# A change to a kernel

A Trainium2 kernel in Tile for eight cores. Each change is traced through the code before it is run; then its result is given, and at the end why.

## The inputs

From the reference program:

~~~python
kernel_name = 'mk_adaln_d1_jaxref_r4_1663d6'
~~~

The reference program's inputs, by name, type and shape, before any split over the cores:

~~~text
L0_attn_hidden_states: bfloat16 [2, 2048, 512]
L0_attn_in_proj_w: bfloat16 [2048, 512]
L0_attn_conv_w: bfloat16 [1024, 1, 4]
L0_attn_conv_b: bfloat16 [1024]
L0_attn_x_proj_w: bfloat16 [160, 1024]
L0_attn_dt_proj_w: bfloat16 [1024, 128]
L0_attn_dt_proj_b: bfloat16 [1024]
L0_attn_A_log: bfloat16 [1024, 16]
L0_attn_D: bfloat16 [1024]
L0_attn_out_proj_w: bfloat16 [512, 1024]
L0_ffn_factors: bfloat16 [8, 512, 512]
L0_ffn_bias: bfloat16 [512]
L0_c: bfloat16 [2, 512]
L0_wmod: bfloat16 [512, 3072]
~~~

## The kernel

This version passes the check below. Lines that stand in the diff are not repeated here, as marked.

~~~python
# ... lines 1 to 3 stand in the diff
from concourse.kernels.custom_comms.mesh import (
    tile_mesh_allgather_device,
    tile_mesh_alltoall_device,
)
BF = mybir.dt.bfloat16
# ... lines 9 to 23 stand in the diff
        "L0_attn_A_log": (W8, None),
        "L0_attn_D": (W8,),
        "L0_attn_out_proj_w": (None, W8),
        "L0_ffn_factors": (None, W8, None),
        "L0_wmod": (None, W8),
    }
def kernel(tc, ins, outs):
# ... lines 31 to 83 stand in the diff
        nc.scalar.dma_start(out=dtb[:], in_=ins["L0_attn_dt_proj_b"][:].rearrange("(p o) -> p o", o=1))
        alog = const.tile([P, NST], BF, name="alog")
# ... lines 86 to 106 stand in the diff
        modp = psm.tile([P, 3, 2], F32, name="modp", tag="mm")
        for j in range(3):
            for k in range(4):
                nc.tensor.matmul(modp[:, j, :], lhsT=wmod[:, k, j * P:(j + 1) * P],
                                 rhs=csil[:, k::4], start=(k == 0), stop=(k == 3))
# ... lines 112 to 133 stand in the diff
        m = const.tile([P, 24], F32, name="m")
        nc.vector.scalar_tensor_tensor(out=m[:], in0=mv3[:, :, 1], scalar=tab[:, 1:2], in1=mtmp[:], op0=ALU.mult, op1=ALU.add)
        ca1 = const.tile([P, 4], F32, name="ca1")
        nc.vector.tensor_scalar(out=ca1[:], in0=m[:, 4:8], scalar1=1.0, scalar2=None, op0=ALU.add)
# ... lines 138 to 301 stand in the diff
                nc.vector.tensor_scalar(out=sg[:], in0=m[:, c0:c0 + 4], scalar1=0.0, scalar2=2.0, op0=ALU.is_ge, op1=ALU.mult)
                ab = const.tile([P, 4], F32, name=nm + "a")
                nc.scalar.activation(ab[:], m[:, c0:c0 + 4], AF.Abs)
                nc.vector.tensor_scalar(out=ab[:], in0=ab[:], scalar1=0.25, scalar2=None, op0=ALU.max)
                gv = const.tile([P, 4], F32, name=nm + "v")
                nc.vector.scalar_tensor_tensor(out=gv[:], in0=sg[:], scalar=-1.0, in1=ab[:], op0=ALU.add, op1=ALU.mult)
                rp = psm.tile([P, 512], F32, name="rp", tag="mm")
                for k in range(4):
                    dg = work.tile([P, P], F32, name="dg")
                    nc.vector.tensor_scalar(out=dg[:], in0=identf[:], scalar1=gv[:, k:k + 1], scalar2=None, op0=ALU.mult)
                    nc.tensor.matmul(rp[:, k * P:(k + 1) * P], lhsT=ones[:], rhs=dg[:], start=True, stop=True)
# ... lines 313 to 365 stand in the diff
~~~

## The check

Each version is built for the chip and then run in the instruction-level simulator with its race detector on. The run must end, and the outputs must be finite and agree with the reference within bounds. A version can fail by a data race, a semaphore race, a deadlock, NaN or inf, wrong values, a read of memory that it has not written, or a refusal by the build. The simulator fills memory that was never written with NaN and refuses most reads of bytes that still belong to an earlier tile. Tile gives a tile its slot at its first write; tiles of one tag take their slots in the order in which the code first writes them, while other ready work may be reordered; a deadlock over slots is found when the kernel is built.

## Change 1, to the kernel above

~~~diff
--- before.py
+++ after.py
@@ -1,3 +1,4 @@
+from contextlib import ExitStack
 import numpy as np
 import concourse.bass as bass
 from concourse import mybir
@@ -9,15 +10,18 @@
 F32 = mybir.dt.float32
 AF = mybir.ActivationFunctionType
 ALU = mybir.AluOpType
+ET = mybir.EngineType
 GROUPS = [list(range(8))]
 W8 = ("core_a", "core_b", "hbm")
 P = 128
 NST = 16
 EPS = 1e-5
+NCH = 4
+TC = 512
+H = 256
 def input_shard_spec():
     return {
         "L0_attn_hidden_states": ("core_a", None, None),
-        "L0_attn_in_proj_w": (W8, None),
         "L0_attn_x_proj_w": (None, W8),
         "L0_attn_dt_proj_w": (W8, None),
         "L0_attn_dt_proj_b": (W8,),
@@ -31,53 +35,60 @@
     nc = tc.nc
     x = ins["L0_attn_hidden_states"]
     out = outs[0]
-    ident_np = np.eye(P, dtype=np.float32)
-    ident_dram = nc.inline_tensor(ident_np, name="ident_f32")
+    ident_dram = nc.inline_tensor(np.eye(P, dtype=np.float32), name="ident_f32")
     table_np = np.zeros((8, 4), np.float32)
     for r in range(8):
         table_np[r, r // 4] = 1.0
         table_np[r, 2] = 0.0 if r % 4 == 0 else 1.0
     table_dram = nc.inline_tensor(table_np, name="core_table")
-    MA, MB = 128, 384
-    PH = [dict(m=MA, base=0), dict(m=MB, base=4 * MA)]
-    from contextlib import ExitStack
     with ExitStack() as es:
         const = es.enter_context(tc.sbuf_pool(name="const", bufs=1))
         work = es.enter_context(tc.sbuf_pool(name="work", bufs=2))
         small = es.enter_context(tc.sbuf_pool(name="small", bufs=4))
-        bcp = es.enter_context(tc.sbuf_pool(name="bcp", bufs=3))
+        bcp = es.enter_context(tc.sbuf_pool(name="bcp", bufs=2))
         scp = es.enter_context(tc.sbuf_pool(name="scp", bufs=3))
-        pst = es.enter_context(tc.psum_pool(name="pst", bufs=2))
-        psm = es.enter_context(tc.psum_pool(name="psm", bufs=3))
-        psy = es.enter_context(tc.psum_pool(name="psy", bufs=2))
+        psm = pst = es.enter_context(tc.psum_pool(name="psm", bufs=3))
+        psb = es.enter_context(tc.psum_pool(name="psb", bufs=2))
+        psy = es.enter_context(tc.psum_pool(name="psy", bufs=1))
+        es.enter_context(tc.manual_schedule(engines={ET.Pool}))
+        def gather(dst, src, pat="R p f -> S p R f"):
+            tile_mesh_allgather_device(tc, dst, src, pat, replica_groups=GROUPS)
+        def a2a(dst, src, pat="R p S f -> S p R f"):
+            tile_mesh_alltoall_device(tc, dst, src, pat, replica_groups=GROUPS)
         pid = nc.sync.partition_id()
         q = pid % 4
+        win = bcp.tile([P, 2, 512], BF, name="win", tag="Bt")
+        for a in range(2):
+            nc.sync.dma_start(out=win[:, a, :], in_=ins["L0_attn_in_proj_w"][bass.ds(pid * P + a * 1024, P), :])
+            if a == 0:
+                xr = [const.tile([P, 512], BF, name=f"xr{c}") for c in range(NCH)]
+                def load_x(c):
+                    for par in range(2):
+                        nc.sync.dma_start(
+                            out=xr[c][par * 64:par * 64 + 64, :],
+                            in_=x[0, bass.ds(q * P + c * TC, P), :].rearrange("(j two) h -> two j h", two=2)[par])
+                load_x(0)
+        identf = const.tile([P, P], F32, name="identf")
+        nc.scalar.dma_start(out=identf[:], in_=ident_dram[:, :])
         cmod = const.tile([8, P], BF, name="cmod")
         nc.scalar.dma_start(out=cmod[:], in_=ins["L0_c"][:, :].rearrange("b (k p) -> (b k) p", p=P))
-        wmod = const.tile([P, 4, 384], BF, name="wmod")
+        wmod = bcp.tile([P, 4, 384], BF, name="wmod", tag="Ct")
         nc.scalar.dma_start(out=wmod[:], in_=ins["L0_wmod"][:, :].rearrange("(k p) n -> p k n", p=P))
-        identf = const.tile([P, P], F32, name="identf")
-        nc.sync.dma_start(out=identf[:], in_=ident_dram[:, :])
-        win = const.tile([P, 2, 512], BF, name="win")
-        nc.scalar.dma_start(out=win[:], in_=ins["L0_attn_in_proj_w"][:, :].rearrange("(a p) h -> p a h", p=P))
+        xh = const.tile([P, 512], BF, name="xh")
+        nc.vector.memset(xh[:], 0.0)
+        for c in range(NCH):
+            o = (q * P + 2045) % 2048 if c == 0 else q * P + (c * TC - 3)
+            nc.sync.dma_start(out=xh[32 * c:32 * c + 3, :], in_=x[0, bass.ds(o, 3), :])
         tab = const.tile([P, 4], F32, name="tab")
         nc.sync.dma_start(out=tab[:], in_=table_dram[bass.ds(pid, 1), :].rearrange("a b -> (a b)").partition_broadcast(P))
-        xA = const.tile([P, 512], BF, name="xA")
-        nc.sync.dma_start(out=xA[:], in_=x[0, bass.ds(q * MA, MA), :])
-        xh = const.tile([64, 512], BF, name="xh")
-        nc.vector.memset(xh[:], 0.0)
-        nc.sync.dma_start(out=xh[0:3, :], in_=x[0, bass.ds((q * MA + 2045) % 2048, 3), :])
-        nc.sync.dma_start(out=xh[32:35, :], in_=x[0, bass.ds(q * MB + (4 * MA - 3), 3), :])
-        xB = const.tile([P, 3, 512], BF, name="xB")
-        nc.sync.dma_start(out=xB[:], in_=x[0, bass.ds(q * MB + 4 * MA, MB), :].rearrange("(t p) h -> p t h", p=P))
+        convw = const.tile([P, 8, 4], BF, name="convw")
+        nc.scalar.dma_start(out=convw[:], in_=ins["L0_attn_conv_w"][:, :, :].rearrange("(k p) o t -> p k (o t)", p=P))
+        convb = const.tile([8, P], BF, name="convb")
+        nc.scalar.dma_start(out=convb[:], in_=ins["L0_attn_conv_b"][:].rearrange("(k p) -> k p", p=P))
         wxp0 = const.tile([P, P], BF, name="wxp0")
         nc.scalar.dma_start(out=wxp0[:], in_=ins["L0_attn_x_proj_w"][0:P, :])
         wxp1 = const.tile([32, P], BF, name="wxp1")
         nc.scalar.dma_start(out=wxp1[:], in_=ins["L0_attn_x_proj_w"][P:160, :])
-        convw = const.tile([P, 8, 4], BF, name="convw")
-        nc.sync.dma_start(out=convw[:], in_=ins["L0_attn_conv_w"][:, :, :].rearrange("(k p) o t -> p k (o t)", p=P))
-        convb = const.tile([8, P], BF, name="convb")
-        nc.sync.dma_start(out=convb[:], in_=ins["L0_attn_conv_b"][:].rearrange("(k p) -> k p", p=P))
         dtw = const.tile([P, P], BF, name="dtw")
         nc.scalar.dma_start(out=dtw[:], in_=ins["L0_attn_dt_proj_w"][:, :])
         dtb = const.tile([P, 1], BF, name="dtb")
@@ -86,21 +97,37 @@
         nc.scalar.dma_start(out=alog[:], in_=ins["L0_attn_A_log"][:, :])
         dvec = const.tile([P, 1], BF, name="dvec")
         nc.scalar.dma_start(out=dvec[:], in_=ins["L0_attn_D"][:].rearrange("(p o) -> p o", o=1))
+        for c in range(1, NCH):
+            load_x(c)
         wout = const.tile([P, 4, P], BF, name="wout")
-        nc.scalar.dma_start(out=wout[:], in_=ins["L0_attn_out_proj_w"][:, :].rearrange("(k p) e -> p k e", p=P))
-        fac = work.tile([64, 8, 512], BF, name="fac", tag="OR", bufs=1)
-        nc.scalar.dma_start(out=fac[:], in_=ins["L0_ffn_factors"][:, :, :].rearrange("r p e -> p r e"))
+        nc.sync.dma_start(out=wout[:], in_=ins["L0_attn_out_proj_w"][:, :].rearrange("(k p) e -> p k e", p=P))
         biasr = const.tile([1, 512], BF, name="biasr")
-        nc.scalar.dma_start(out=biasr[:], in_=ins["L0_ffn_bias"][:].rearrange("(o e) -> o e", o=1))
+        nc.sync.dma_start(out=biasr[:], in_=ins["L0_ffn_bias"][:].rearrange("(o e) -> o e", o=1))
         ident = const.tile([P, P], BF, name="ident")
         nc.vector.tensor_copy(ident[:], identf[:])
         ones = const.tile([P, P], F32, name="ones")
         nc.gpsimd.memset(ones[:], 1.0)
-        ones1 = const.tile([1, P], BF, name="ones1")
-        nc.gpsimd.memset(ones1[:], 1.0)
+        onesb = const.tile([16, P], BF, name="onesb")
+        nc.gpsimd.memset(onesb[:], 1.0)
         epst = const.tile([P, 1], F32, name="epst")
         nc.gpsimd.memset(epst[:], EPS)
-        ctp = pst.tile([P, 8], BF, name="ctp", tag="tr")
+        nhalf = const.tile([P, 1], F32, name="nhalf")
+        nc.gpsimd.memset(nhalf[:], -0.5)
+        S = [const.tile([P, 4, 2, H + 2], BF, name=f"S{g}") for g in range(4)]
+        for g in range(4):
+            nc.gpsimd.memset(S[g][:, :, :, 0:1], 0.0)
+        WT = []
+        wt_my = []
+        for a in range(2):
+            tp = pst.tile([P, 512], BF, name="tpw", tag="mm")
+            for k in range(4):
+                nc.tensor.transpose(tp[:, k * P:(k + 1) * P], win[:, a, k * P:(k + 1) * P], ident[:])
+            wm = const.tile([P, 512], BF, name=f"wt_my{a}")
+            nc.vector.tensor_copy(wm[:], tp[:])
+            wt_my.append(wm)
+            WT.append(const.tile([P, 8, 512], BF, name=f"WT{a}"))
+        gather(WT[0][:], wt_my[0][:])
+        ctp = pst.tile([P, 8], BF, name="ctp", tag="mm")
         nc.tensor.transpose(ctp[:], cmod[:], ident[0:8, 0:8])
         csil = const.tile([P, 8], BF, name="csil")
         nc.scalar.activation(csil[:], ctp[:], AF.Silu)
@@ -112,22 +139,15 @@
         mods = const.tile([P, 6], F32, name="mods")
         nc.vector.tensor_copy(mods[:], modp[:].rearrange("p j b -> p (j b)"))
         modall = const.tile([P, 8, 6], F32, name="modall")
-        tile_mesh_allgather_device(tc, modall[:], mods[:], "R p f -> S p R f", replica_groups=GROUPS)
-        wt_my = const.tile([P, 4, 2 * P], BF, name="wt_my")
-        for k in range(4):
-            tp = pst.tile([P, 2 * P], BF, name="tpw", tag="tr")
-            for a in range(2):
-                nc.tensor.transpose(tp[:, a * P:(a + 1) * P], win[:, a, k * P:(k + 1) * P], ident[:])
-            nc.vector.tensor_copy(wt_my[:, k, :], tp[:])
-        WT = const.tile([P, 8, 4 * 2 * P], BF, name="WT")
-        tile_mesh_allgather_device(tc, WT[:], wt_my[:].rearrange("p k e -> p (k e)"), "R p f -> S p R f", replica_groups=GROUPS)
+        gather(modall[:], mods[:])
         xp_my = const.tile([P, 160], BF, name="xp_my")
-        tp = pst.tile([P, 160], BF, name="tpx", tag="tr")
+        tp = pst.tile([P, 160], BF, name="tpx", tag="mm")
         nc.tensor.transpose(tp[:, 0:P], wxp0[:], ident[:])
         nc.tensor.transpose(tp[:, P:160], wxp1[:], ident[0:32, 0:32])
         nc.vector.tensor_copy(xp_my[:], tp[:])
         XPT = const.tile([P, 8, 160], BF, name="XPT")
-        tile_mesh_allgather_device(tc, XPT[:], xp_my[:], "R p f -> S p R f", replica_groups=GROUPS)
+        gather(XPT[:], xp_my[:])
+        gather(WT[1][:], wt_my[1][:])
         mv3 = modall[:].rearrange("p r (j b) -> p (r j) b", b=2)
         mtmp = const.tile([P, 24], F32, name="mtmp")
         nc.vector.tensor_scalar(out=mtmp[:], in0=mv3[:, :, 0], scalar1=tab[:, 0:1], scalar2=None, op0=ALU.mult)
@@ -138,164 +158,254 @@
         cb1 = const.tile([P, 4], F32, name="cb1")
         nc.vector.tensor_scalar(out=cb1[:], in0=m[:, 16:20], scalar1=1.0, scalar2=None, op0=ALU.add)
         sa, sb = m[:, 0:4], m[:, 12:16]
-        cbp = pst.tile([P, 8], BF, name="cbp", tag="tr")
+        cbp = pst.tile([P, 8], BF, name="cbp", tag="mm")
         nc.tensor.transpose(cbp[:], convb[:], ident[0:8, 0:8])
         cbt = const.tile([P, 8], F32, name="cbt")
         nc.vector.tensor_copy(cbt[:], cbp[:])
         convwf = const.tile([P, 32], F32, name="convwf")
         nc.vector.tensor_copy(convwf[:], convw[:].rearrange("p k t -> p (k t)"))
-        cdiag = const.tile([P, 32, P], BF, name="cdiag")
+        cdiag = work.tile([P, 32, P], BF, name="cdiag", tag="OR", bufs=1)
         for i in range(32):
-            nc.vector.tensor_scalar(out=cdiag[:, i, :], in0=ident[:], scalar1=convwf[:, i:i + 1], scalar2=None, op0=ALU.mult)
-        tp = pst.tile([P, P], BF, name="tpd", tag="tr")
+            if i % 8 < 5:
+                nc.vector.tensor_scalar(out=cdiag[:, i, :], in0=ident[:], scalar1=convwf[:, i:i + 1], scalar2=None, op0=ALU.mult)
+            else:
+                nc.scalar.activation(cdiag[:, i, :], ident[:], AF.Copy, scale=convwf[:, i:i + 1])
+        tp = pst.tile([P, P], BF, name="tpd", tag="mm")
         nc.tensor.transpose(tp[:], dtw[:], ident[:])
         dtwt = const.tile([P, P], BF, name="dtwt")
         nc.vector.tensor_copy(dtwt[:], tp[:])
-        aneg = const.tile([P, NST], F32, name="aneg")
-        nc.scalar.activation(aneg[:], alog[:], AF.Exp)
-        nc.vector.tensor_scalar(out=aneg[:], in0=aneg[:], scalar1=-1.0, scalar2=None, op0=ALU.mult)
         dtbf = const.tile([P, 1], F32, name="dtbf")
         nc.vector.tensor_copy(dtbf[:], dtb[:])
         dvf = const.tile([P, 1], F32, name="dvf")
         nc.vector.tensor_copy(dvf[:], dvec[:])
         ddiag = const.tile([P, P], BF, name="ddiag")
         nc.vector.tensor_scalar(out=ddiag[:], in0=ident[:], scalar1=dvf[:], scalar2=None, op0=ALU.mult)
-        def layernorm(src, rows, dst):
+        aneg = const.tile([P, NST], F32, name="aneg")
+        def ln_stats(src, rows, on_pool):
             st = small.tile([P, 6], F32, name="st")
             nc.vector.bn_stats(st[:rows], src)
             mvt = small.tile([P, 2], F32, name="mvt")
             nc.vector.bn_aggr(mvt[:rows], st[:rows])
             rs = small.tile([P, 1], F32, name="rs")
-            nc.scalar.activation(rs[:rows], mvt[:rows, 1:2], AF.Ln, bias=epst[:rows])
-            rs2 = small.tile([P, 1], F32, name="rs2")
-            nc.scalar.activation(rs2[:rows], rs[:rows], AF.Exp, scale=-0.5)
-            nc.vector.tensor_scalar(out=dst, in0=src, scalar1=mvt[:rows, 0:1], scalar2=rs2[:rows],
+            if on_pool:
+                ve = small.tile([P, 1], F32, name="ve")
+                nc.gpsimd.tensor_tensor(out=ve[:rows], in0=mvt[:rows, 1:2], in1=epst[:rows], op=ALU.add)
+                nc.gpsimd.tensor_tensor(out=rs[:rows], in0=ve[:rows], in1=nhalf[:rows], op=ALU.pow)
+            else:
+                lv = small.tile([P, 1], F32, name="ve")
+                nc.scalar.activation(lv[:rows], mvt[:rows, 1:2], AF.Ln, bias=epst[:rows])
+                nc.scalar.activation(rs[:rows], lv[:rows], AF.Exp, scale=-0.5)
+            return mvt, rs
+        def layernorm(src, rows, dst, on_pool):
+            mvt, rs = ln_stats(src, rows, on_pool)
+            nc.vector.tensor_scalar(out=dst, in0=src, scalar1=mvt[:rows, 0:1], scalar2=rs[:rows],
                                     op0=ALU.subtract, op1=ALU.mult)
-        xhn = const.tile([64, 512], BF, name="xhn")
-        layernorm(xh[:], 64, xhn[:])
-        def front(pi):
-            ph = PH[pi]
-            mm_, w = ph["m"], ph["m"] + 3
-            nt = mm_ // P
-            xt = [xA[:]] if pi == 0 else [xB[:, t, :] for t in range(3)]
-            for t in range(nt):
-                layernorm(xt[t], P, xt[t])
-            hT = const.tile([P, 4, w], BF, name=f"hT{pi}")
-            r0 = 32 * pi
-            for k in range(4):
-                tp = pst.tile([P, w + 1], BF, name="tph", tag="tr")
-                nc.tensor.transpose(tp[:, 0:3], xhn[r0:r0 + 3, k * P:(k + 1) * P], ident[r0:r0 + 3, r0:r0 + 3])
+        xhn = xh
+        UG, DL, BC = [None] * NCH, [None] * NCH, [None] * NCH
+        def front(chs):
+            first = chs[0] == 0
+            nt = len(chs)
+            w = P + 3
+            mm_ = nt * P
+            tag = "A" if first else "B"
+            xn = work.tile([P, nt, 512], BF, name=f"xn{tag}", tag="e1", bufs=1)
+            for t, c in enumerate(chs):
+                layernorm(xr[c][:], P, xn[:, t, :], first)
+                yield
+            if first:
+                layernorm(xh[:], P, xhn[:], first)
+            hT = const.tile([P, 4, nt, w], BF, name=f"hT{tag}")
+            for k in range(4):
+                tp = pst.tile([P, nt, P + 4], BF, name="tph", tag="mm")
+                for t, c in enumerate(chs):
+                    nc.tensor.transpose(tp[:, t, P:P + 3], xhn[32 * c:32 * c + 3, k * P:(k + 1) * P], ident[32 * c:32 * c + 3, 32 * c:32 * c + 3])
+                    nc.tensor.transpose(tp[:, t, 0:P], xn[:, t, k * P:(k + 1) * P], ident[:])
+                nc.scalar.activation(hT[:, k, :, 0:3], tp[:, :, P:P + 3], AF.Identity, scale=ca1[:, k:k + 1], bias=sa[:, k:k + 1])
                 for t in range(nt):
-                    nc.tensor.transpose(tp[:, 4 + t * P:4 + (t + 1) * P], xt[t][:, k * P:(k + 1) * P], ident[:])
-                nc.vector.tensor_scalar(out=hT[:, k, 0:3], in0=tp[:, 0:3], scalar1=ca1[:, k:k + 1], scalar2=sa[:, k:k + 1], op0=ALU.mult, op1=ALU.add)
-                nc.scalar.activation(hT[:, k, 3:w], tp[:, 4:4 + mm_], AF.Identity, scale=ca1[:, k:k + 1], bias=sa[:, k:k + 1])
-            if pi == 0:
-                nc.vector.tensor_scalar(out=hT[:, :, 0:3], in0=hT[:, :, 0:3], scalar1=tab[:, 2:3], scalar2=None, op0=ALU.mult)
-            u = work.tile([P, 8, mm_], BF, name=f"u{pi}", tag="ug")
-            g = work.tile([P, 8, mm_], BF, name=f"g{pi}", tag="ug")
+                    o_ = hT[:, k, t, 3:w].rearrange("p (j two) -> p two j", two=2)
+                    i_ = tp[:, t, 0:P].rearrange("p (two j) -> p two j", two=2)
+                    if first:
+                        nc.vector.tensor_scalar(out=o_, in0=i_, scalar1=ca1[:, k:k + 1], scalar2=sa[:, k:k + 1], op0=ALU.mult, op1=ALU.add)
+                    else:
+                        nc.scalar.activation(o_, i_, AF.Identity, scale=ca1[:, k:k + 1], bias=sa[:, k:k + 1])
+                yield
+            if first:
+                nc.vector.tensor_scalar(out=hT[:, :, 0, 0:3], in0=hT[:, :, 0, 0:3], scalar1=tab[:, 2:3], scalar2=None, op0=ALU.mult)
+            if first:
+                ug = const.tile([P, 8, nt, 2, P], BF, name="ugA")
+            else:
+                ug = work.tile([P, 8, nt, 2, P], BF, name="ugB", tag="late", bufs=1)
+            def deint(ap):
+                return ap.rearrange("p t (j two) -> p t two j", two=2)
+            hps = {}
+            def inproj(e):
+                pp = psm.tile([P, nt, w], F32, name="ph", tag="mm")
+                for k in range(4):
+                    nc.tensor.matmul(pp[:], lhsT=WT[0][:, e, k * P:(k + 1) * P], rhs=hT[:, k, :, :], start=(k == 0), stop=(k == 3))
+                hp = work.tile([P, nt, w], BF, name="hp" + tag, bufs=3)
+                if first and e % 2 == 0:
+                    nc.vector.tensor_copy(hp[:], pp[:])
+                else:
+                    nc.scalar.activation(hp[:], pp[:], AF.Copy)
+                hps[e] = hp
+            def conv(e):
+                pc = pst.tile([P, nt, P], F32, name="pc", tag="mm")
+                for t in range(4):
+                    nc.tensor.matmul(pc[:], lhsT=cdiag[:, e * 4 + t, :], rhs=hps[e][:, :, t:t + P], start=(t == 0), stop=(t == 3))
+                nc.scalar.activation(ug[:, e, :, 0, :].rearrange("p t (two j) -> p t two j", two=2), deint(pc[:]),
+                                     AF.Silu if first else AF.Identity, bias=cbt[:, e:e + 1])
+            def gate(e):
+                pp = psm.tile([P, nt, P], F32, name="pg", tag="mm")
+                for k in range(4):
+                    nc.tensor.matmul(pp[:], lhsT=WT[1][:, e, k * P:(k + 1) * P], rhs=hT[:, k, :, 3:w], start=(k == 0), stop=(k == 3))
+                nc.scalar.activation(ug[:, e, :, 1, :].rearrange("p t (two j) -> p t two j", two=2), deint(pp[:]),
+                                     AF.Silu if first else AF.Identity)
+            inproj(0)
             for e in range(8):
-                pp = psm.tile([P, 512], F32, name="ph", tag="mm")
-                for k in range(4):
-                    nc.tensor.matmul(pp[:, 0:w], lhsT=WT[:, e // 2, k * 256 + (e % 2) * P:k * 256 + (e % 2) * P + P],
-                                     rhs=hT[:, k, :], start=(k == 0), stop=(k == 3))
-                hp = work.tile([P, 3 + MB], BF, name="hp", bufs=3)
-                if pi == 0:
-                    nc.vector.tensor_copy(hp[:, 0:w], pp[:, 0:w])
-                else:
-                    nc.scalar.activation(hp[:, 0:w], pp[:, 0:w], AF.Copy)
-                pc = psm.tile([P, 512], F32, name="pc", tag="mm")
-                for t in range(4):
-                    nc.tensor.matmul(pc[:, 0:mm_], lhsT=cdiag[:, e * 4 + t, :], rhs=hp[:, t:t + mm_], start=(t == 0), stop=(t == 3))
-                nc.scalar.activation(u[:, e, :], pc[:, 0:mm_], AF.Silu, bias=cbt[:, e:e + 1])
-            U = const.tile([P, 8, mm_], BF, name=f"U{pi}")
-            tile_mesh_alltoall_device(tc, U[:], u[:], "R p S f -> S p R f", replica_groups=GROUPS)
-            dl = const.tile([P, mm_], BF, name=f"dl{pi}")
-            bc = const.tile([32, mm_], BF, name=f"bc{pi}")
-            pd = psm.tile([P, 512], F32, name="pd", tag="mm")
+                if e < 7:
+                    inproj(e + 1)
+                conv(e)
+                yield
+            if not first:
+                for e in range(8):
+                    gate(e)
+                    yield
+                flat = ug[:].rearrange("p e t s f -> p (e t s f)")
+                nc.scalar.activation(flat, flat, AF.Silu)
+            dl = const.tile([P, mm_], BF, name=f"dl{tag}")
+            bc = const.tile([32, mm_], BF, name=f"bc{tag}")
+            pb = psm.tile([32, nt, P], F32, name="pb", tag="mm")
             for e in range(8):
-                nc.tensor.matmul(pd[:, 0:mm_], lhsT=XPT[:, e, 0:P], rhs=u[:, e, :], start=(e == 0), stop=(e == 7))
-            nc.scalar.activation(dl[:], pd[:, 0:mm_], AF.Copy)
-            pb = psm.tile([32, 512], F32, name="pb", tag="mm")
+                nc.tensor.matmul(pb[:], lhsT=XPT[:, e, P:160], rhs=ug[:, e, :, 0, :], start=(e == 0), stop=(e == 7))
+            nc.vector.tensor_copy(bc[:], pb[:].rearrange("p t f -> p (t f)"))
+            pd = psm.tile([P, nt, P], F32, name="pd", tag="mm")
             for e in range(8):
-                nc.tensor.matmul(pb[:, 0:mm_], lhsT=XPT[:, e, P:160], rhs=u[:, e, :], start=(e == 0), stop=(e == 7))
-            nc.scalar.activation(bc[:], pb[:, 0:mm_], AF.Copy)
-            DL = const.tile([P, 8, mm_], BF, name=f"DL{pi}")
-            tile_mesh_allgather_device(tc, DL[:], dl[:], "R p f -> S p R f", replica_groups=GROUPS)
-            BC = nc.dram_tensor(f"BC{pi}", [32, 8, mm_], BF)
-            tile_mesh_allgather_device(tc, BC[:, :, :], bc[:], "R p f -> S p R f", replica_groups=GROUPS)
-            for e in range(8):
-                pp = psm.tile([P, 512], F32, name="pg", tag="mm")
-                ge = e + 8
-                for k in range(4):
-                    nc.tensor.matmul(pp[:, 0:mm_], lhsT=WT[:, ge // 2, k * 256 + (ge % 2) * P:k * 256 + (ge % 2) * P + P],
-                                     rhs=hT[:, k, 3:w], start=(k == 0), stop=(k == 3))
-                nc.scalar.activation(g[:, e, :], pp[:, 0:mm_], AF.Silu)
-            GT = const.tile([P, 8, mm_], BF, name=f"G{pi}")
-            tile_mesh_alltoall_device(tc, GT[:], g[:], "R p S f -> S p R f", replica_groups=GROUPS)
-            ph.update(U=U, DL=DL, BC=BC, G=GT)
-        carry = const.tile([P, 2, NST], F32, name="carry")
-        nc.gpsimd.memset(carry[:], 0.0)
-        def scan_unit(pi, b, off, T, ypair):
-            ph = PH[pi]
-            mm_ = ph["m"]
-            lo = b * 4 * mm_ + off
-            U = ph["U"][:].rearrange("p r f -> p (r f)")[:, lo:lo + T]
-            G = ph["G"][:].rearrange("p r f -> p (r f)")[:, lo:lo + T]
-            DL = ph["DL"][:].rearrange("p r f -> p (r f)")[:, lo:lo + T]
-            BC = ph["BC"][:, :, :].rearrange("n r f -> n (r f)")
-            pd = psm.tile([P, 512], F32, name="pdt", tag="mm")
-            nc.tensor.matmul(pd[:, 0:T], lhsT=dtwt[:], rhs=DL, start=True, stop=True)
-            e1 = work.tile([P, 512], F32, name="e1", bufs=1)
-            nc.vector.tensor_scalar(out=e1[:, 0:T], in0=pd[:, 0:T], scalar1=dtbf[:], scalar2=30.0, op0=ALU.add, op1=ALU.min)
-            e2 = e1
-            nc.scalar.activation(e2[:, 0:T], e1[:, 0:T], AF.Exp)
-            e3 = e1
-            nc.scalar.activation(e3[:, 0:T], e2[:, 0:T], AF.Ln, bias=1.0)
-            dt = work.tile([P, 512], F32, name="dt")
-            nc.vector.scalar_tensor_tensor(out=dt[:, 0:T], in0=pd[:, 0:T], scalar=dtbf[:], in1=e3[:, 0:T], op0=ALU.add, op1=ALU.max)
-            dtu = work.tile([P, 512], BF, name="dtu")
-            nc.gpsimd.tensor_tensor(out=dtu[:, 0:T], in0=dt[:, 0:T], in1=U, op=ALU.mult)
-            yp = psy.tile([P, 512], F32, name="yp")
-            nc.tensor.matmul(yp[:, 0:T], lhsT=ddiag[:], rhs=U, start=True, stop=False)
-            for gi in range(4):
-                Bt = bcp.tile([P, 4, 512], BF, name="Bt")
-                nc.sync.dma_start(out=Bt[:, :, 0:T], in_=BC[gi * 4:gi * 4 + 4, lo:lo + T].partition_broadcast(P))
-                Ct = bcp.tile([P, 4, 512], BF, name="Ct")
-                nc.sync.dma_start(out=Ct[:, :, 0:T], in_=BC[16 + gi * 4:20 + gi * 4, lo:lo + T].partition_broadcast(P))
-                db = scp.tile([P, 4, 512], BF, name="db", bufs=2)
-                nc.vector.tensor_tensor(out=db[:, :, 0:T], in0=dtu[:, 0:T].unsqueeze(1).broadcast_to([P, 4, T]),
-                                        in1=Bt[:, :, 0:T], op=ALU.mult)
-                s4 = scp.tile([P, 4, 512], BF, name="s4")
-                for j in range(4):
-                    n = gi * 4 + j
-                    da = scp.tile([P, 512], F32, name="da", bufs=4)
-                    nc.scalar.activation(da[:, 0:T], dt[:, 0:T], AF.Exp, scale=aneg[:, n:n + 1])
-                    nc.vector.tensor_tensor_scan(out=s4[:, j, 0:T], data0=da[:, 0:T], data1=db[:, j, 0:T],
-                                                 initial=carry[:, b, n:n + 1], op0=ALU.mult, op1=ALU.add)
-                nc.vector.tensor_copy(carry[:, b, gi * 4:gi * 4 + 4], s4[:, :, T - 1])
-                z4 = scp.tile([P, 4, 512], BF, name="z4", bufs=2)
-                nc.gpsimd.tensor_tensor(out=z4[:, :, 0:T], in0=s4[:, :, 0:T], in1=Ct[:, :, 0:T], op=ALU.mult)
-                for j in range(4):
-                    nc.tensor.matmul(yp[:, 0:T], lhsT=ident[:], rhs=z4[:, j, 0:T], start=False, stop=(gi == 3 and j == 3))
-            nc.vector.tensor_tensor(out=ypair[:, b, 0:T], in0=yp[:, 0:T], in1=G, op=ALU.mult)
-        prep = {}
+                nc.tensor.matmul(pd[:], lhsT=XPT[:, e, 0:P], rhs=ug[:, e, :, 0, :], start=(e == 0), stop=(e == 7))
+            nc.scalar.activation(dl[:], pd[:].rearrange("p t f -> p (t f)"), AF.Copy)
+            yield
+            BCd = nc.dram_tensor(f"BC{tag}", [32, nt * 2, 8, 64], BF)
+            gather(BCd[:, :, :, :], bc[:].rearrange("p (t j) -> p t j", j=64), "R p t j -> S p t R j")
+            DLt = const.tile([P, 8, nt, P], BF, name=f"DL{tag}")
+            gather(DLt[:].rearrange("p r t f -> p r (t f)"), dl[:])
+            yield
+            if first:
+                Ut = const.tile([P, 8, P], BF, name="U_A")
+                Gt = const.tile([P, 8, P], BF, name="G_A")
+                a2a(Ut[:], ug[:, :, 0, 0, :])
+                for e in range(8):
+                    gate(e)
+                a2a(Gt[:], ug[:, :, 0, 1, :])
+                UG[0] = (Ut[:], Gt[:])
+            else:
+                UGt = const.tile([P, 8, nt, 2, P], BF, name=f"UG{tag}")
+                a2a(UGt[:].rearrange("p r t s f -> p r (t s f)"), ug[:].rearrange("p r t s f -> p r (t s f)"))
+                for t, c in enumerate(chs):
+                    UG[c] = (UGt[:, :, t, 0, :], UGt[:, :, t, 1, :])
+            for t, c in enumerate(chs):
+                DL[c] = DLt[:, :, t, :]
+                BC[c] = BCd[:, 2 * t:2 * t + 2, :, :].rearrange("n t r j -> n t (r j)")
+            yield
+        def pview(ap):
+            return ap.rearrange("p r (t j) -> p t r j", t=2)
+        chunk = [dict() for _ in range(NCH)]
+        def prep(c):
+            d = chunk[c]
+            U = pview(UG[c][0])
+            DLv = pview(DL[c])
+            dt = work.tile([P, 2, TC], F32, name="dt")
+            e1 = work.tile([P, 2, TC], F32, name="e1", bufs=1)
+            pds = []
+            for par in range(2):
+                pd = psm.tile([P, TC], F32, name="pdt", tag="mm")
+                nc.tensor.matmul(pd[:], lhsT=dtwt[:], rhs=DLv[:, par], start=True, stop=True)
+                nc.vector.tensor_scalar(out=e1[:, par, :], in0=pd[:], scalar1=dtbf[:], scalar2=30.0, op0=ALU.add, op1=ALU.min)
+                nc.scalar.activation(e1[:, par, :], e1[:, par, :], AF.Exp)
+                nc.scalar.activation(e1[:, par, :], e1[:, par, :], AF.Ln, bias=1.0)
+                nc.vector.scalar_tensor_tensor(out=dt[:, par, :], in0=pd[:], scalar=dtbf[:], in1=e1[:, par, :], op0=ALU.add, op1=ALU.max)
+                yield
+            dts = work.tile([P, TC], F32, name="dts")
+            nc.vector.tensor_tensor(out=dts[:], in0=dt[:, 0, :], in1=dt[:, 1, :], op=ALU.add)
+            dtu = work.tile([P, 2, TC], BF, name="dtu")
+            nc.vector.tensor_tensor(out=dtu[:].rearrange("p t (r j) -> p t r j", j=64), in0=dt[:].rearrange("p t (r j) -> p t r j", j=64), in1=U, op=ALU.mult)
+            yield
+            bs = small.tile([16, TC], BF, name="bs", bufs=2)
+            nc.sync.dma_start(out=bs[:], in_=BC[c][0:16, 0, :])
+            cs = small.tile([16, TC], BF, name="cs", bufs=2)
+            nc.sync.dma_start(out=cs[:], in_=BC[c][16:32, 0, :])
+            bcm = small.tile([16, TC], BF, name="bcm", bufs=2)
+            nc.vector.tensor_tensor(out=bcm[:], in0=bs[:], in1=cs[:], op=ALU.mult)
+            pq = psm.tile([P, TC], F32, name="pq", tag="mm")
+            nc.tensor.matmul(pq[:], lhsT=onesb[:], rhs=bcm[:], start=True, stop=True)
+            q0 = work.tile([P, TC], BF, name="q0")
+            nc.vector.tensor_tensor(out=q0[:], in0=pq[:], in1=dtu[:, 0, :], op=ALU.mult)
+            d.update(dt=dt, dts=dts, dtu=dtu, q0=q0, U=U)
+            yield
+        def scan(c, hooks):
+            d = chunk[c]
+            dt, dts, dtu = d["dt"], d["dts"], d["dtu"]
+            yp = psy.tile([P, 2, TC], F32, name="yp")
+            for par in range(2):
+                nc.tensor.matmul(yp[:, par, :], lhsT=ddiag[:], rhs=d["U"][:, par], start=True, stop=False)
+            nc.tensor.matmul(yp[:, 0, :], lhsT=ident[:], rhs=d["q0"][:], start=False, stop=False)
+            for n in range(NST):
+                if n % 2 == 0:
+                    Bt = bcp.tile([P, 2, 2, TC], BF, name="Bt", tag="Bt")
+                    nc.sync.dma_start(out=Bt[:], in_=BC[c][n:n + 2].partition_broadcast(P))
+                    Ct = bcp.tile([P, 2, 2, TC], BF, name="Ct", tag="Ct")
+                    nc.sync.dma_start(out=Ct[:], in_=BC[c][16 + n:18 + n].partition_broadcast(P))
+                i = n % 2
+                a01 = scp.tile([P, 2, TC], BF, name="a01")
+                nc.scalar.activation(a01[:], dt[:], AF.Exp, scale=aneg[:, n:n + 1])
+                a2 = scp.tile([P, TC], F32, name="a2")
+                nc.scalar.activation(a2[:], dts[:], AF.Exp, scale=aneg[:, n:n + 1])
+                b = scp.tile([P, 2, TC], BF, name="b")
+                nc.vector.tensor_tensor(out=b[:], in0=dtu[:], in1=Bt[:, i], op=ALU.mult)
+                pr = scp.tile([P, TC], BF, name="pr")
+                nc.vector.tensor_tensor(out=pr[:], in0=a01[:, 1, :], in1=b[:, 0, :], op=ALU.mult)
+                pb2 = psb.tile([P, TC], F32, name="pb2")
+                nc.tensor.matmul(pb2[:], lhsT=ident[:], rhs=b[:, 1, :], start=True, stop=False)
+                nc.tensor.matmul(pb2[:], lhsT=ident[:], rhs=pr[:], start=False, stop=True)
+                s = S[n // 4]
+                for bb in range(2):
+                    sl = slice(bb * H, (bb + 1) * H)
+                    nc.vector.tensor_tensor_scan(out=s[:, n % 4, bb, 1:H + 1], data0=a2[:, sl], data1=pb2[:, sl],
+                                                 initial=s[:, n % 4, bb, 0:1], op0=ALU.mult, op1=ALU.add)
+                w_ = scp.tile([P, 2, H], BF, name="w")
+                nc.vector.tensor_tensor(out=w_[:], in0=a01[:, 0, :].rearrange("p (b h) -> p b h", b=2), in1=s[:, n % 4, :, 0:H], op=ALU.mult)
+                z = scp.tile([P, 2, TC], BF, name="z")
+                nc.gpsimd.tensor_tensor(out=z[:, 1, :].rearrange("p (b h) -> p b h", b=2), in0=s[:, n % 4, :, 1:H + 1],
+                                        in1=Ct[:, i, 1, :].rearrange("p (b h) -> p b h", b=2), op=ALU.mult)
+                nc.gpsimd.tensor_tensor(out=z[:, 0, :], in0=w_[:].rearrange("p b h -> p (b h)"), in1=Ct[:, i, 0, :], op=ALU.mult)
+                for par in (1, 0):
+                    nc.tensor.matmul(yp[:, par, :], lhsT=ident[:], rhs=z[:, par, :], start=False, stop=(n == NST - 1))
+                if n % 4 == 3 and c < NCH - 1:
+                    nc.scalar.activation(s[:, :, :, 0:1], s[:, :, :, H:H + 1], AF.Copy)
+                for h in hooks.get(n, ()):
+                    h()
+            ys = work.tile([P, 8, P], BF, name="ys")
+            nc.vector.tensor_tensor(out=pview(ys[:]), in0=yp[:].rearrange("p t (r j) -> p t r j", j=64), in1=pview(UG[c][1]), op=ALU.mult)
+            d["ys"] = ys
+        wts = {}
         def out_prep():
-            tp = pst.tile([P, 512], BF, name="tpo", tag="tr")
+            tp = pst.tile([P, 512], BF, name="tpo", tag="mm")
             for k in range(4):
                 nc.tensor.transpose(tp[:, k * P:(k + 1) * P], wout[:, k, :], ident[:])
             wo_my = const.tile([P, 512], BF, name="wo_my")
             nc.scalar.activation(wo_my[:], tp[:], AF.Copy)
-            WOT = const.tile([P, 8, 512], BF, name="WOT")
-            tile_mesh_allgather_device(tc, WOT[:], wo_my[:], "R p f -> S p R f", replica_groups=GROUPS)
+            fac = work.tile([64, 8, 512], BF, name="fac", tag="OR", bufs=1)
+            nc.sync.dma_start(out=fac[:], in_=ins["L0_ffn_factors"][:, :, :].rearrange("r p e -> p r e"))
+            WOF = work.tile([P, 12, 512], BF, name="WOF", tag="late", bufs=1)
+            WO, WF = WOF[:, 0:8], WOF[:, 8:12]
+            gather(WO, wo_my[:])
             pf = psm.tile([64, 512], F32, name="pf", tag="mm")
             for r in range(8):
                 nc.tensor.matmul(pf[:], lhsT=ident[0:64, 0:64], rhs=fac[:, r, :], start=(r == 0), stop=(r == 7))
             wf_my = const.tile([64, 512], BF, name="wf_my")
             nc.scalar.activation(wf_my[:], pf[:], AF.Copy, scale=float(8 ** -0.5))
             WFd = nc.dram_tensor("WFd", [8, 64, 512], BF)
-            tile_mesh_allgather_device(tc, WFd[:, :, :], wf_my[:], "R p f -> S R p f", replica_groups=GROUPS)
-            WF = const.tile([P, 4, 512], BF, name="WF")
-            nc.sync.dma_start(out=WF[:], in_=WFd[:, :, :].rearrange("(k t) p e -> (t p) k e", t=2))
+            gather(WFd[:, :, :], wf_my[:], "R p f -> S R p f")
+            nc.sync.dma_start(out=WF, in_=WFd[:, :, :].rearrange("(k t) p e -> (t p) k e", t=2))
+            yield
             rows = {}
             for nm, c0 in (("ga", 8), ("gb", 20)):
                 sg = const.tile([P, 4], F32, name=nm + "s")
@@ -313,53 +423,92 @@
                 row = const.tile([P, 512], F32, name=nm + "row")
                 nc.scalar.activation(row[:], rp[:], AF.Copy)
                 rows[nm] = row
-            WO = WOT
-            nc.gpsimd.tensor_tensor(out=WO[:], in0=WOT[:], in1=rows["ga"][:].unsqueeze(1).broadcast_to([P, 8, 512]), op=ALU.mult)
-            WF2 = WF
-            nc.gpsimd.tensor_tensor(out=WF2[:], in0=WF[:], in1=rows["gb"][:].unsqueeze(1).broadcast_to([P, 4, 512]), op=ALU.mult)
+                yield
+            for e in range(8):
+                nc.vector.tensor_tensor(out=WO[:, e, :], in0=WO[:, e, :], in1=rows["ga"][:], op=ALU.mult)
+                if e % 2:
+                    yield
+            for k in range(4):
+                nc.vector.tensor_tensor(out=WF[:, k, :], in0=WF[:, k, :], in1=rows["gb"][:], op=ALU.mult)
             br = const.tile([1, 512], BF, name="br")
-            nc.gpsimd.tensor_tensor(out=br[:], in0=biasr[:], in1=rows["gb"][0:1, :], op=ALU.mult)
-            prep.update(WO=WO, WF=WF2, br=br)
-        def out_phase(t0, T, ypair):
-            mt = T // 4
-            xr = work.tile([P, 512], BF, name="xr")
-            nc.sync.dma_start(out=xr[0:mt, :], in_=x[0, bass.ds(q * mt + t0, mt), :])
-            yin = ypair[:, :, 0:T].rearrange("p b (q f) -> p (b q) f", q=4)
-            YR = work.tile([P, 8, mt], BF, name="YR", tag="YR")
-            yr = YR[:]
-            tile_mesh_alltoall_device(tc, yr, yin, "R p S f -> S p R f", replica_groups=GROUPS)
-            po = psm.tile([P, 512], F32, name="po", tag="mm")
+            nc.vector.tensor_tensor(out=br[:], in0=biasr[:], in1=rows["gb"][0:1, :], op=ALU.mult)
+            wts.update(WO=WO, WF=WF, br=br)
+            yield
+        def out_phase(c):
+            ys = chunk[c]["ys"]
+            YR = work.tile([P, 8, P], BF, name="YR")
+            a2a(YR[:], ys[:])
+            yield
+            po = psm.tile([P, 512], F32, name="po", tag="po", bufs=1)
+            nc.tensor.matmul(po[:], lhsT=ident[:], rhs=xr[c][:], start=True, stop=False)
             for e in range(8):
-                nc.tensor.matmul(po[0:mt, :], lhsT=yr[:, e, :], rhs=prep["WO"][:, e, :], start=(e == 0), stop=(e == 7))
-            x2 = work.tile([P, 512], F32, name="x2")
-            nc.vector.tensor_tensor(out=x2[0:mt], in0=po[0:mt, :], in1=xr[0:mt], op=ALU.add)
+                nc.tensor.matmul(po[:], lhsT=YR[:, e, :], rhs=wts["WO"][:, e, :], start=False, stop=(e == 7))
+            yield
+            mvt, rs = ln_stats(po[:], P, False)
+            nm = small.tile([P, 1], F32, name="nm")
+            nc.vector.scalar_tensor_tensor(out=nm[:], in0=mvt[:, 0:1], scalar=-1.0, in1=rs[:], op0=ALU.mult, op1=ALU.mult)
             xn2 = work.tile([P, 512], BF, name="xn2")
-            layernorm(x2[0:mt], mt, xn2[0:mt])
+            nc.scalar.activation(xn2[:], po[:], AF.Identity, scale=rs[:], bias=nm[:])
+            yield
             h2 = work.tile([P, 4, P], BF, name="h2")
-            tp = pst.tile([P, 4, P], BF, name="tp2", tag="tr")
-            for k in range(4):
-                nc.tensor.transpose(tp[:, k, 0:mt], xn2[0:mt, k * P:(k + 1) * P], ident[0:mt, 0:mt])
-            for k in range(4):
-                nc.scalar.activation(h2[:, k, 0:mt], tp[:, k, 0:mt], AF.Identity, scale=cb1[:, k:k + 1], bias=sb[:, k:k + 1])
-            pf = psm.tile([P, 512], F32, name="pfo", tag="mm")
-            nc.tensor.matmul(pf[0:mt, :], lhsT=ones1[:, 0:mt], rhs=prep["br"][:], start=True, stop=False)
-            for k in range(4):
-                nc.tensor.matmul(pf[0:mt, :], lhsT=h2[:, k, 0:mt], rhs=prep["WF"][:, k, :], start=False, stop=(k == 3))
+            tp = pst.tile([P, 4, P], BF, name="tp2", tag="mm")
+            for k in range(4):
+                nc.tensor.transpose(tp[:, k, :], xn2[:, k * P:(k + 1) * P], ident[:])
+            for k in range(4):
+                nc.scalar.activation(h2[:, k, :], tp[:, k, :], AF.Identity, scale=cb1[:, k:k + 1], bias=sb[:, k:k + 1])
+            yield
+            nc.tensor.matmul(po[:], lhsT=onesb[0:1, :], rhs=wts["br"][:], start=False, stop=False, skip_group_check=True)
+            for k in range(4):
+                nc.tensor.matmul(po[:], lhsT=h2[:, k, :], rhs=wts["WF"][:, k, :], start=False, stop=(k == 3), skip_group_check=True)
             ot = work.tile([P, 512], BF, name="ot")
-            nc.vector.tensor_tensor(out=ot[0:mt], in0=pf[0:mt, :], in1=x2[0:mt], op=ALU.add)
+            nc.scalar.activation(ot[:], po[:], AF.Copy)
+            yield
             OR = work.tile([P, 8, 512], BF, name="OR", tag="OR", bufs=1)
-            tile_mesh_allgather_device(tc, OR[0:mt], ot[0:mt], "R p f -> S p R f", replica_groups=GROUPS)
+            gather(OR[:], ot[:])
             for b in range(2):
-                nc.sync.dma_start(out=out[b, t0:t0 + T, :].rearrange("(q p) h -> p q h", q=4), in_=OR[0:mt, 4 * b:4 * b + 4, :])
-        front(0)
-        ypA = work.tile([P, 2, 512], BF, name="ypA", tag="yp")
-        for b in range(2):
-            scan_unit(0, b, 0, 512, ypA)
-        front(1)
-        out_prep()
-        out_phase(0, 512, ypA)
-        for c in range(4):
-            ypB = work.tile([P, 2, MB], BF, name="ypB", tag="yp")
-            for b in range(2):
-                scan_unit(1, b, c * MB, MB, ypB)
-            out_phase(4 * MA + c * MB, MB, ypB)
+                for par in range(2):
+                    nc.sync.dma_start(
+                        out=out[b, c * TC:(c + 1) * TC, :].rearrange("(q j two) h -> two j q h", q=4, two=2)[par],
+                        in_=OR[par * 64:par * 64 + 64, 4 * b:4 * b + 4, :])
+            yield
+        def run(g):
+            for _ in g:
+                pass
+        def step(g):
+            return lambda: next(g, None)
+        def drain(g):
+            return lambda: run(g)
+        run(front([0]))
+        nc.scalar.activation(aneg[:], alog[:], AF.Exp)
+        nc.vector.tensor_scalar(out=aneg[:], in0=aneg[:], scalar1=-1.0, scalar2=None, op0=ALU.mult)
+        run(prep(0))
+        fB = front([1, 2, 3])
+        op = out_prep()
+        for c in range(NCH):
+            hooks = {n: [] for n in range(NST)}
+            if c == 0:
+                for n in range(0, 12):
+                    hooks[n] += [step(fB)] * 2
+                hooks[11] += [drain(fB)]
+                for n in range(12, 15):
+                    hooks[n] += [step(op)]
+                pg = prep(1)
+                for n in (13, 14):
+                    hooks[n] += [step(pg)] * 2
+                hooks[15] += [drain(pg)]
+            else:
+                if c == 1:
+                    hooks[0] += [step(op)] * 2
+                    hooks[1] += [step(op)] * 2
+                    hooks[2] += [drain(op)]
+                og = out_phase(c - 1)
+                for n in range(2, 12):
+                    hooks[n] += [step(og)]
+                hooks[12] += [drain(og)]
+                if c < NCH - 1:
+                    pg = prep(c + 1)
+                    for n in (10, 11, 12, 13):
+                        hooks[n] += [step(pg)]
+                    hooks[14] += [drain(pg)]
+            scan(c, hooks)
+        run(out_phase(NCH - 1))
~~~

### Trace

1. Hunks in order.
- Header: `ET`, `NCH`, `TC`, `H`; `L0_attn_in_proj_w` loses its shard entry.
- Pools and loads: `psm = pst` (bufs 3), `psb` 2, `psy` 1, `bcp` 2; Pool order manual; `win` under "Bt", `wmod` under "Ct"; `xr` in parity order.
- Constants: `onesb`, `nhalf`, `S`; `WT` split in two gathers.
- Setup: `cdiag` under tag "OR"; `aneg` written later.
- Front: generator, `ug`, `BCd`, parity split.
- Scan: pairs of time steps, `pb2`, `yp` of two banks.
- `out_prep`, `out_phase`: generators, tags "OR" and "late", `po` accumulated over two stages.
- Driver: hooks.

2. PSUM banks. Tag "mm" has 3 slots; its widest tile is 2 KiB (`ph` with nt=3: 393 × 4 = 1572 B). "po" has 1, `pb2` 2, and `yp` at 2 × 512 × 4 = 4 KiB takes two. 3+1+2+2 = 8 of 8. Each matmul output stays in one bank: `yp[:, par, :]` is exactly one.

3. SBUF in bytes, rounded to 32.
- const: loads and small constants to `nhalf` 10240; `S` 16512; `wt_my` and `WT` 18432; mod, xp and diag group 4192; `hT` 4224; `ugA` 4096; `dl`, `bc` 2048; `DL` 8192; `U_A`, `G_A`, `UGB` 16384; output weights and rows 7360. Sum 91680.
- work: `dt` 8192, `e1` 4096, `dts` 4096, `dtu` 4096, `q0` 2048, `hp` 3264, "late" 12288, "OR" 8192, `ys` 4096, `YR` 4096, `xn2`, `h2`, `ot` 6144, `dg` 1024. Sum 61632.
- small 6784, bcp 16384, scp 30720.
Total 207200 against about 208 KiB. It fits by about 5,600; buffers inside the mesh helpers are not printed.

4. Weight rows. The tensor is now whole, and `bass.ds(pid * P + a * 1024, P)` reads at most 896+1024+128 = 2048 rows. `WT[0][:, e, k*P..]` therefore holds u-channel block e and `WT[1]` gate block e, as `inproj` and `gate` index them.

5. Parity order. `xr[c]` partition par*64+j holds row 2j+par. The transpose gives columns (two j); `o_` is `"p (j two) -> p two j"` and `i_` is `"p (two j) -> p two j"`, so `hT` returns to time order before the convolution. `deint` turns the result back to (two j). `po` rows inherit that order from `YR`, matching `xr`; the output DMA takes `"(q j two) h -> two j q h"`[par] from partitions par*64. Consistent from end to end.

6. Halos. For c=0, q=1: (128+2045)%2048 = 125, rows 125..127. For c=0, q=0 rows 2045..2047 come in and `tab[:, 2:3]` zeroes them. For c=3, q=0: 1533..1535. Other partitions of `xh` come from the memset, so the 128-row layernorm reads written data, with variance 0 plus EPS. Does the odd count of 3 damage a neighbour? By the Trainium skill's PSUM page a 2-byte transpose of odd count zeroes the half-word after it: column P+3, which the width P+4 leaves spare. Starts at t*264+256 bytes are 4-byte aligned.

7. Row tiles in that bank. Transposes from partitions 32, 64 and 96 go into one `tph` bank. Do two row tiles meet there? The issue order is small(32), full, small(64), full, small(96), full, so two distinct small tiles are never neighbours; a 128-row transpose, which spans all rows, lies between each pair. The skill page's hazard is stated for different row tiles of one tiling mode.

8. Recurrence. `a2` = exp(A(dt0+dt1)); `pb2` = b1 + a1·b0; the scan stores odd-step states at 1..H with the carry at 0. z1 = s[1:H+1]·C1. The even output is C0·(a0·s_prev + b0): `w_` reads `s[..., 0:H]`, and `q0` = (ΣB0C0)·dtu0 by `onesb`, K=16. Columns are (r j) = b*256+q*64+j, so `sl` splits the batches. Carry: at n=3,7,11,15 column H is copied to column 0 after `w_` and z of that group in code; Tile orders the overlap. On c=0 column 0 is the Pool memset.

9. Tag lifetimes.
- "OR": `cdiag` last read in `conv(7)` of fB, drained at hook 11; `fac` first written at hook 12; `OR` after `pf`.
- "late": `ugB` last read by its a2a, before hook 12; `WOF` after.
- "e1": `xnA`, `e1` of prep(0), `xnB`, `e1` of prep(1) at hook 13. The last read of each precedes the next first write in code.
- "mm": no tile is held across a yield.
No slot cycle appears.

10. Generators. fB has 3+4+8+8+3 = 26 yields; 24 steps and the drain at n=11 finish it, so `UG[1]` and `BC[1]` exist when prep(1) starts at 13. `op` takes three steps at 12..14 in c=0; in c=1 `hooks[2]` drains it before the first `step(og)`, so `wts["WO"]` exists at the second step of `og`. `prep(c+1)` ends by hook 14, before `scan(c+1)` reads `chunk`. `dt` and `dtu` with bufs 2 hold c and c+1 only. `aneg` is written before the first scan.

11. `po` group. `start=True` on the residual, eight more, then `bn_stats` and `xn2` read it, then matmuls with `start=False`. The last of the eight has `stop=(e == 7)`, so the reads come after the group's stop, and engine reads do not touch the written bits, so the later matmuls add. `po` has its own bank, so no other start clears them; `ot` closes the chain.

12. Operand legality. Pool touches only SBUF (`mvt`, `epst`, `s`, `Ct`, `w_`). VectorE instructions take one PSUM input: `pd` with `e1`, `pq` with `dtu`, `pb2` with `a2`, `yp` with the gate. Could `rhs=DLv[:, par]` of [P,8,64] against `pd[:]` of [P,512] be refused? Both have 512 columns; no printed line decides a stricter shape check, nor Pool's support of `ALU.pow`.

13. BC layout. `BCd` [32, 2nt, 8, 64] is filled from `bc` split at j=64; `BC[c]` yields [32, 2, 512], rows 0..15 B and 16..31 C, as `bs`, `cs`, `Bt`, `Ct` read.

14. Weighing. No lifetime, index or value fault was met. The riskiest new access is the resumed accumulation into `po` after it is read; its sole bank, through `tag="po", bufs=1`, and `start=False` close it. Residual risk sits in builder checks on unflattened matmul operands, in Pool's pow and in the roughly 5,600 spare bytes. The forecast is that the version passes.

Verdict before the run: it passes the check (chance of passing: 77 in 100).

### Result

The version failed with a data race.

~~~text
concourse.bass_interp.WorkerRaceCondition: Worker process crashed during simulation: 1 (exit code 1), 2 (exit code 1), 3 (exit code 1), 4 (exit code 1), 5 (exit code 1), 6 (exit code 1), 7 (exit code 1), 8 (exit code 1)
Worker 1 raised bass_rust.PsumBankConflict: PSUM bank conflict (core 0): PE WRITE(tph_664) and the earlier PE WRITE(tph_664) both use PSUM bank 1, partitions 0-31, and nothing orders them: the earlier instruction is PE instruction #300 and engine PE is only synchronized with PE instructions through #296. PSUM collision: two Tensor Engine matmuls from different row tiles (stationary operands at SBUF partitions 32 and 64, tiling mode 32x128) write the same PSUM bank quadrant (partitions 0-127 and 0-127) without ordering. The PE array runs different row tiles of one tiling mode concurrently; on t [cut]
Prior Instruction I-665 :  PE Matmult wait:S[DVE_88]>=71 out=[dt.bfloat16@tph_664_set+128:[[396, 128], [1, 3]]] in=[dt.bfloat16@ident_171_set+4128:[[128, 3], [1, 3]], dt.bfloat16@xh_137_set+16384:[[512, 3], [1, 128]]] start_tensor_calc=True stop_tensor_calc=True is_transpose=True tile_size=(32, 128) tile_position=(32, 0) ldweights=False  layer=timed_kernel
Current Instruction I-667 :  PE Matmult out=[dt.bfloat16@tph_664_set+260:[[396, 128], [1, 3]]] in=[dt.bfloat16@ident_171_set+8256:[[128, 3], [1, 3]], dt.bfloat16@xh_137_set+32768:[[512, 3], [1, 128]]] start_tensor_calc=True stop_tensor_calc=True is_transpose=True tile_size=(32, 128) tile_position=(64, 0) ldweights=False  layer=timed_kernel
Prior Instruction Traceback:
File "kernel.py", line 513, in kernel
scan(c, hooks)
File "kernel.py", line 384, in scan
h()
File "kernel.py", line 478, in <lambda>
return lambda: next(g, None)
File "kernel.py"
~~~

## Trying a fix

The message names two PE writes of `tph_664` in PSUM bank 1: I-665 from row tile 32 and I-667 from row tile 64, mode 32x128. PE instruction #300 is ordered only behind those through #296. They are the halo transposes of `xhn[32 * c:32 * c + 3]` for c=1 and c=2 in `front([1, 2, 3])`. Step 7 met this pair and dismissed it, since a 128-row transpose is issued between them; but queue order, whatever stands between, is no wait. The line with `tp[:, t, P:P + 3]` set it off by putting row tiles 32, 64 and 96 in one bank; c=3 has the same slip. A repair must leave one row position per bank. Transposing the whole written `xhn` block once per k does so without more tiles or waits. No other printed tile mixes such row tiles.

~~~diff
--- before.py
+++ after.py
@@ -217,9 +217,10 @@
             hT = const.tile([P, 4, nt, w], BF, name=f"hT{tag}")
             for k in range(4):
-                tp = pst.tile([P, nt, P + 4], BF, name="tph", tag="mm")
+                tp = pst.tile([P, nt + 1, P], BF, name="tph", tag="mm")
+                nc.tensor.transpose(tp[:, nt, :], xhn[:, k * P:(k + 1) * P], ident[:])
+                halo = tp[:, nt, :].rearrange("p (c j) -> p c j", j=32)[:, chs[0]:chs[0] + nt, 0:3]
                 for t, c in enumerate(chs):
-                    nc.tensor.transpose(tp[:, t, P:P + 3], xhn[32 * c:32 * c + 3, k * P:(k + 1) * P], ident[32 * c:32 * c + 3, 32 * c:32 * c + 3])
                     nc.tensor.transpose(tp[:, t, 0:P], xn[:, t, k * P:(k + 1) * P], ident[:])
-                nc.scalar.activation(hT[:, k, :, 0:3], tp[:, :, P:P + 3], AF.Identity, scale=ca1[:, k:k + 1], bias=sa[:, k:k + 1])
+                nc.scalar.activation(hT[:, k, :, 0:3], halo, AF.Identity, scale=ca1[:, k:k + 1], bias=sa[:, k:k + 1])
                 for t in range(nt):
                     o_ = hT[:, k, t, 3:w].rearrange("p (j two) -> p two j", two=2)
~~~

Every write of `tph` now uses all 128 rows, so no two row tiles meet. Columns 32c to 32c+2 of the halo block hold the three rows of chunk c; the memset and the 128-row layernorm make every source row finite. The tile takes at most 4 × 256 = 1024 bytes of one bank. The strided `halo` view is a small risk. A larger one is a later fault in the scan, the resumed `po` group or the gathers, which the stopped run may have hidden. Chance of passing: 77 in 100.

The patched version passed the check.

The run confirms that the patched version, not run on a chip, passes the check. The patch cures the fault and gives up only the three-row transposes; both `front` calls now transpose the whole `xhn` block. In the message, "#300" is "the earlier instruction", the write from row tile 32; the later write is not synchronized with it. "Must leave one row position per bank" is too strong: a wait would also order the writes.

## Why change 1 failed

The rule, from the message and the Trainium skill's PSUM page, is that different row tiles of one tiling mode may not write the same quadrant of one bank at once, and software must order them. Tile adds only queue order between TensorE accesses to one bank of one PSUM tile. Before the change, each `front(pi)` put a single halo into its own `tp`. On a chip such overlapping writes raise the collision error or give wrong data; whether these two really overlap there was not run.

The trace in hindsight. Step 7 found the exact place and closed it wrongly. It said "a 128-row transpose, which spans all rows, lies between each pair", and took that as separation. No cited rule says so; the skill page leaves synchronization to software, and no wait stands between the `t` iterations of one k. The printed `32 * c` starts, one `tp` tile for all `chs`, and its slot of one bank were enough to see it. Step 14 then left the place out of its residual risks.

The c=2 and c=3 pair has the same form; no run reported it, and the patch removed it together with the reported pair.

Step 6 holds on the odd count of 3: the spare column closes it. Step 12's open questions on `ALU.pow` and operand shapes are answered by the patched version, which keeps both and passes.

To carry over. When several transposes or matmuls use different row tiles of one tiling mode (here, three-row operands that start at different 32-partition offsets) and write the same quadrant of one PSUM bank, look for a real wait or an explicit drain between them; an intervening full-height instruction on the same engine is neither.
